# A change to a kernel

A Trainium2 kernel in Tile. Each change is traced through the code before it is run; then its result is given, and at the end why.

## The inputs

From the reference program:

~~~python
kernel_name = 'mk_conv_seq_d2_conv_nchw512_101b3e'
~~~

The reference program's inputs, by name, type and shape:

~~~text
x: float32 [8, 512, 32, 32]
L0_conv_gn_w: float32 [512]
L0_conv_gn_b: float32 [512]
L0_conv_qkv_w: float32 [1536, 512]
L0_conv_qkv_b: float32 [1536]
L0_conv_proj_w: float32 [512, 512]
L0_conv_proj_b: float32 [512]
L1_conv_wq: float32 [512, 512]
L1_conv_wk: float32 [512, 512]
L1_conv_wv: float32 [512, 512]
L1_conv_wo: float32 [512, 512]
L1_conv_ln_w: float32 [512]
L1_conv_ln_b: float32 [512]
~~~

## The kernel

This version passes the check below. Parts that the changes do not touch are left out, as marked.

~~~python
from contextlib import ExitStack
import concourse.bass as bass
import concourse.tile as tile
from concourse import mybir
from concourse.bass import ts
from concourse.masks import make_identity, make_lower_triangular
from concourse._compat import with_exitstack
F32 = mybir.dt.float32
BF16 = mybir.dt.bfloat16
I32 = mybir.dt.int32
AF = mybir.ActivationFunctionType
ALU = mybir.AluOpType
AX = mybir.AxisListType
PSUM = bass.MemoryType.PSUM
DRAM = bass.MemoryType.DRAM
P = 128
B = 8
C = 512
N = 1024
CT = C // P
NB = N // P
NH = 2
HALF = N // NH
HEADS = 8
HD = 64
NPAIR = HEADS // 2
GROUP = 16
TOP = 256
RT = TOP // P
GN_EPS = 1e-5
LN_EPS = 1e-5
QK_SCALE = HD ** -0.5
SEL_SCALE = C ** -0.5
CLIP = 80.0
XT = 4
ET = mybir.EngineType
ORDERED = {ET.PE, ET.DVE, ET.Activation, ET.Pool}
F32_MAX = 3.4028234663852886e38
RSQRT_GUESS = 0x5F3759DF
SLOT = """
# ... lines 41 to 46 left out
BATCH = """
# ... lines 48 to 59 left out
END = """
# ... lines 61 to 92 left out
def in_order(text):
    steps = []
    for word in text.split():
        name = word.rstrip("+-")
        ahead = word.count("+") - word.count("-")
        kind = name.rstrip("0123456789")
        steps.append((kind, ahead, int(name[len(kind):] or 0)))
    return steps
@with_exitstack
def attention_then_topk_attention(
# ... lines 103 to 115 left out
    woT: bass.AP,
    ln_w: bass.AP,
    ln_b: bass.AP,
    out: bass.AP,
):
    nc = tc.nc
    const = ctx.enter_context(tc.tile_pool(name="const", bufs=1))
    dram = ctx.enter_context(tc.tile_pool(name="dram", bufs=1, space=DRAM))
    x1_dram = [dram.tile([P, CT, N], F32, tag=f"x1d{b}", name=f"x1d{b}") for b in range(B)]
    ident = const.tile([P, P], F32, tag="ident", name="ident")
    make_identity(nc, ident)
    def vector_of(src, cols, name):
        t = const.tile([P, cols], F32, tag=name, name=name)
        nc.scalar.dma_start(t, src)
        return t
    def rsqrt(pool, ve, cols, name):
        y = pool.tile([P, cols], F32, tag="rs_y", name=f"rs_y_{name}")
        h = pool.tile([P, cols], I32, tag="rs_h", name=f"rs_h_{name}")
        nc.vector.tensor_scalar(h, ve.bitcast(I32), 1, None, ALU.logical_shift_right)
        nc.vector.tensor_scalar(y.bitcast(I32), h, -1, RSQRT_GUESS, ALU.mult, ALU.add)
        t = pool.tile([P, cols], F32, tag="rs_t", name=f"rs_t_{name}")
        for three in (3.0, 12.0, 768.0):
            nc.vector.tensor_mul(t, y, y)
            nc.vector.tensor_mul(t, t, ve)
            nc.vector.scalar_tensor_tensor(y, t, three, y, ALU.subtract, ALU.mult)
        return y, -1.0 / 8192.0
    xp = ctx.enter_context(tc.tile_pool(name="xp", bufs=1))
    wide = ctx.enter_context(tc.tile_pool(name="wide", bufs=1))
    keep_pool = ctx.enter_context(tc.tile_pool(name="r1", bufs=2))
    x_dram = [dram.tile([N, C], F32, tag=f"sx{b}", name=f"sx{b}") for b in range(B)]
    v_dram = [dram.tile([N, C], F32, tag=f"sv{b}", name=f"sv{b}") for b in range(B)]
    a_dram = [dram.tile([TOP, C], F32, tag=f"sa{b}", name=f"sa{b}") for b in range(B)]
    lw = vector_of(ln_w, CT, "lw")
    lb = vector_of(ln_b, CT, "lb")
    before = const.tile([P, P], F32, tag="before", name="before")
    iota_f = const.tile([P, TOP], F32, tag="iota_f", name="iota_f")
    token = const.tile([P, NB, 2], BF16, tag="token", name="token")
    def constants():
        make_lower_triangular(nc, before, val=1.0, diag=False)
        nc.gpsimd.iota(
            iota_f, pattern=[[1, TOP]], base=0, channel_multiplier=0,
            allow_small_or_imprecise_dtypes=True,
        )
        part = const.tile([P, 2, NB], F32, tag="part", name="part")
        nc.gpsimd.iota(
            part[:, 0, :], pattern=[[0, NB]], base=0, channel_multiplier=1,
            allow_small_or_imprecise_dtypes=True,
        )
        nc.gpsimd.iota(
            part[:, 1, :], pattern=[[P, NB]], base=0, channel_multiplier=0,
            allow_small_or_imprecise_dtypes=True,
        )
        nc.vector.tensor_copy(token, part.rearrange("p k a -> p a k"))
    def load_x1(b):
        if b % 2:
            t = pools["x2"].tile([P, CT, N], F32, tag="x2", name=f"x1_{b}")
        else:
            t = xp.tile([P, CT, N], F32, tag="x1", name=f"x1_{b}")
        for c in range(CT):
            nc.sync.dma_start(t[:, c, :], x1_dram[b][:, c, :])
        x1[b] = t
    def load_layer1():
        t = wide.tile([P, CT, 3 * C], F32, tag="w3", name="w1")
        for i, (name, src) in enumerate((("q", wqT), ("k", wkT), ("vo", None))):
            w[name] = t[:, :, ts(i, C)]
        load_x1(0)
        for name, src in (("q", wqT), ("k", wkT)):
            nc.sync.dma_start(w[name], src.rearrange("(k p) o -> p k o", p=P))
    tiles, pools, x1, w = {}, {"r1": keep_pool}, {}, {}
    def bank(key):
        if key not in tiles:
            tiles[key] = pools["g"].tile(
                [P, C], F32, tag="g", name="b_" + "_".join(map(str, key))
            )
        return tiles[key]
    def get(pool, key, shape, tag, bufs, dtype=F32):
        if key not in tiles:
            name = "_".join(map(str, key))
            tiles[key] = pools[pool].tile(shape, dtype, tag=tag, name=name, bufs=bufs)
        return tiles[key]
    def row(b, j):
        pt = bank(("pt", b, j))
        for c in range(CT):
            nc.tensor.transpose(pt[:, ts(c, P)], x1[b][:, c, ts(j, P)], ident)
    def square(b, j):
        norm = get("r1", ("norm", b), [P, NB], "norm", 2)
        sq = keep_pool.tile([P, C], F32, tag="sq", name=f"sq_{b}_{j}", bufs=1)
        nc.scalar.activation(sq, tiles["pt", b, j], AF.Square, accum_out=norm[:, j : j + 1])
    def keep_row(b, j):
        nc.scalar.copy(get("r1", ("xT", b, j), [P, C], "xT", XT), tiles["pt", b, j])
    def put(b, j):
        nc.scalar.dma_start(x_dram[b][ts(j, P), :], tiles["xT", b, j])
    def finite(b, _):
        norm = tiles["norm", b]
        fin = keep_pool.tile([P, NB], F32, tag="fin", name=f"fin_{b}")
        nc.vector.tensor_scalar(fin, norm, 0.0, F32_MAX, ALU.max, ALU.min)
        col = get("r1", ("col", b), [P, NB], "col", 2)
        nc.vector.scalar_tensor_tensor(col, norm, F32_MAX, fin, ALU.is_le, ALU.mult)
    def spread_row(b, j):
        pi = bank(("pi", b, j))
        for i in range(NB // 2):
            nb = j * (NB // 2) + i
            nc.tensor.transpose(
                pi[:, ts(i, P)], tiles["col", b][:, nb : nb + 1].broadcast_to([P, P]), ident
            )
    def imp(b, j):
        t = get("rp", ("imp", b), [P, N], "imp", 1)
        nc.scalar.copy(t[:, ts(j, HALF)], tiles["pi", b, j])
    def count(b, j):
        cnt = get("r1", ("count", b), [P, 3, NB], "count", 2)
        imps = tiles["imp", b]
        mine = tiles["col", b][:, j : j + 1]
        lo, hi = j * P, (j + 1) * P
        junk = tiles.get("junk")
        if junk is None:
            junk = pools["rp"].tile([P, N], F32, tag="junk", name=f"junk_{b}_{j}", bufs=1)
        if lo:
            nc.vector.tensor_scalar(
                junk[:, :lo], imps[:, :lo], mine, None, ALU.is_ge, ALU.add,
                accum_out=cnt[:, 0, j : j + 1],
            )
        else:
            nc.vector.memset(cnt[:, 0, 0:1], 0.0)
        nc.vector.tensor_scalar(
            junk[:, lo:], imps[:, lo:], mine, None, ALU.is_gt, ALU.add,
            accum_out=cnt[:, 1, j : j + 1],
        )
        nc.vector.scalar_tensor_tensor(
            junk[:, lo:hi], imps[:, lo:hi], mine, before, ALU.is_equal, ALU.mult,
            accum_out=cnt[:, 2, j : j + 1],
        )
    def vo(b, j):
        pv = bank(("pv", b, j))
        for k in range(CT):
            nc.tensor.matmul(
                pv, x1[b][:, k, ts(j, P)], w["vo"][:, k, :],
                start=(k == 0), stop=(k == CT - 1),
            )
    def vkeep(b, j):
        if ("V", b) not in tiles:
            if b % 3:
                tiles["V", b] = pools["up"].tile([P, NB, C], F32, tag=f"V{b % 3}", name=f"V_{b}")
            else:
                tiles["V", b] = xp.tile([P, CT, N], F32, tag="x0", name=f"V_{b}").rearrange(
                    "p c (a n) -> p (c a) n", n=C
                )
        V = tiles["V", b]
        nc.scalar.copy(V[:, j, :], tiles["pv", b, j])
    def vput(b, j):
        nc.scalar.dma_start(v_dram[b][ts(j, P), :], tiles["V", b][:, j, :])
    def place(b, _):
        cnt = tiles["count", b]
        t = get("rp", ("place", b), [P, NB], "place", 2)
        nc.vector.tensor_add(t, cnt[:, 0, :], cnt[:, 1, :])
        nc.vector.tensor_add(t, t, cnt[:, 2, :])
        nc.vector.tensor_copy(get("rp", ("at", b), [P, NB], "at", 4, mybir.dt.uint32), t)
    def pick(b, j):
        for i in range(NB // 2):
            nb = j * (NB // 2) + i
            t = get("rp", ("pick", b, nb), [P, TOP], "pick", NB, BF16)
            nc.vector.tensor_scalar(
                t, iota_f, tiles["place", b][:, nb : nb + 1], None, ALU.is_equal
            )
    def holder(b, _):
        pn = bank(("pn", b))
        for rb in range(RT):
            for nb in range(NB):
                nc.tensor.matmul(
                    pn[:, ts(rb, 2)], tiles["pick", b, nb][:, ts(rb, P)], token[:, nb, :],
                    start=(nb == 0), stop=(nb == NB - 1),
                )
    def who(b, _):
        f = pools["rp"].tile([P, RT], F32, tag="who", name=f"who_{b}")
        pn = tiles["pn", b][:, : 2 * RT].rearrange("p (r k) -> p r k", k=2)
        nc.vector.tensor_reduce(f, pn, AX.X, ALU.add)
        nc.vector.tensor_copy(get("rp", ("who", b), [P, RT], "holder", 2, mybir.dt.uint32), f)
    def gather(name, pool, src):
        def step(b, _):
            t = get(pool, (name, b), [P, RT, C], name, 2)
            for rb in range(RT):
                nc.gpsimd.indirect_dma_start(
                    t[:, rb, :], None, src[b][:, :],
                    bass.IndirectOffsetOnAxis(
                        ap=tiles["who", b][:, rb : rb + 1], axis=0
                    ),
                    bounds_check=N - 1, oob_is_err=False,
                )
        return step
    def selt(b, j):
        pt = bank(("st", b, j)).rearrange("p (a n) -> p a n", n=TOP)
        for a in range(2):
            for rb in range(RT):
                nc.tensor.transpose(
                    pt[:, a, ts(rb, P)], tiles["sel", b][:, rb, ts(2 * j + a, P)], ident
                )
    def selk(b, j):
        t = get("mp", ("selT", b), [P, CT, TOP], "selT", 1)
        nc.scalar.copy(
            t[:, 2 * j : 2 * j + 2, :],
            tiles["st", b, j].rearrange("p (a n) -> p a n", n=TOP),
        )
    def qk(b, i):
        which, rb = divmod(i, RT)
        pp = bank(("pp", b, i))
        for k in range(CT):
            nc.tensor.matmul(
                pp, tiles["selT", b][:, k, ts(rb, P)], w["qk"[which]][:, k, :],
                start=(k == 0), stop=(k == CT - 1),
            )
    def stats(b, i):
        bs = pools["mp"].tile([P, 6], F32, tag="bs", name=f"lbs_{b}_{i}", bufs=4)
        nc.vector.bn_stats(bs, tiles["pp", b, i])
        mv = get("mp", ("mv", b, i), [P, 2], "mv", 6)
        nc.vector.bn_aggr(mv, bs)
        nc.vector.tensor_scalar_add(
            get("mp", ("ve", b, i), [P, 1], "ve", 6), mv[:, 1:2], LN_EPS
        )
    def root(b, i):
        nc.scalar.activation(
            get("mp", ("sd", b, i), [P, 1], "sd", 6), tiles["ve", b, i], AF.Sqrt
        )
    def normal(b, i):
        which, rb = divmod(i, RT)
        ve, y = tiles["ve", b, i], tiles["sd", b, i]
        nc.vector.reciprocal(y, y)
        t = pools["mp"].tile([P, 1], F32, tag="nt", name=f"nt_{b}_{i}", bufs=4)
# ... lines 342 to 344 left out
        nc.vector.tensor_mul(t, t, y)
        rows_ = get("mp", ("rows", b, which), [P, RT, C], "rows", 2)
        nc.vector.tensor_scalar(
            rows_[:, rb, :], tiles["pp", b, i], tiles["mv", b, i][:, 0:1], t,
            ALU.subtract, ALU.mult,
        )
    def normt(b, i):
        which, c2 = divmod(i, CT // 2)
        pt = bank(("nt", b, i)).rearrange("p (a n) -> p a n", n=TOP)
        for a in range(2):
            for rb in range(RT):
                nc.tensor.transpose(
                    pt[:, a, ts(rb, P)],
                    tiles["rows", b, which][:, rb, ts(2 * c2 + a, P)], ident,
                )
    def scale(b, i):
        which, c2 = divmod(i, CT // 2)
        pt = tiles["nt", b, i].rearrange("p (a n) -> p a n", n=TOP)
        t = get("mp", ("t", b, which), [P, CT, TOP], "t" + "qk"[which], 1)
        for a in range(2):
            c = 2 * c2 + a
            if which == 0:
                nc.scalar.activation(
                    t[:, c, :], pt[:, a, :], AF.Identity,
                    bias=lb[:, c : c + 1], scale=lw[:, c : c + 1],
                )
            else:
                nc.vector.tensor_scalar(
                    t[:, c, :], pt[:, a, :], lw[:, c : c + 1], lb[:, c : c + 1],
                    ALU.mult, ALU.add,
                )
    def score(b, rb):
        if ("sc", b) not in tiles:
            bank(("sc", b))
        psc = tiles["sc", b].rearrange("p (a n) -> p a n", n=TOP)
        for k in range(CT):
            nc.tensor.matmul(
                psc[:, rb, :], tiles["t", b, 0][:, k, ts(rb, P)], tiles["t", b, 1][:, k, :],
                start=(k == 0), stop=(k == CT - 1),
            )
    def clip(b, _):
        psc = tiles["sc", b].rearrange("p (a n) -> p a n", n=TOP)
        fin = pools["mp"].tile([P, RT, TOP], F32, tag="sfin", name=f"sfin_{b}", bufs=1)
        nc.vector.tensor_scalar(fin, psc, 0.0, 0.0, ALU.mult, ALU.is_equal)
        s = get("mp", ("s", b), [P, RT, TOP], "s", 1)
        nc.vector.tensor_scalar(s, psc, SEL_SCALE, CLIP, ALU.mult, ALU.min)
        nc.vector.scalar_tensor_tensor(s, s, -CLIP, fin, ALU.max, ALU.mult)
        nc.vector.tensor_reduce(
            get("mp", ("nm", b), [P, RT], "nm", 2), s, AX.X, ALU.max, negate=True
        )
    def exp(b, _):
        s, den = tiles["s", b], get("mp", ("den", b), [P, RT], "den", 2)
        for rb in range(RT):
            nc.scalar.activation(
                s[:, rb, :], s[:, rb, :], AF.Exp, bias=tiles["nm", b][:, rb : rb + 1],
                accum_out=den[:, rb : rb + 1],
            )
    def inv(b, _):
        nc.vector.reciprocal(tiles["den", b], tiles["den", b])
    def probt(b, _):
        pt = bank(("ppt", b)).rearrange("p (a n) -> p a n", n=TOP)
        for jb in range(RT):
            for rb in range(RT):
                nc.tensor.transpose(
                    pt[:, jb, ts(rb, P)], tiles["s", b][:, rb, ts(jb, P)], ident
                )
    def probk(b, _):
        nc.scalar.copy(
            get("mp", ("sT", b), [P, RT, TOP], "sT", 1),
            tiles["ppt", b].rearrange("p (a n) -> p a n", n=TOP),
        )
    def att(b, rb):
        pa = bank(("pa", b, rb))
        for jb in range(RT):
            nc.tensor.matmul(
                pa, tiles["sT", b][:, jb, ts(rb, P)], tiles["vs", b][:, jb, :],
                start=(jb == 0), stop=(jb == RT - 1),
            )
    def attk(b, rb):
        t = get("mp", ("att", b), [P, RT, C], "att", 1)
        nc.vector.tensor_scalar_mul(
            t[:, rb, :], tiles["pa", b, rb], tiles["den", b][:, rb : rb + 1]
        )
    def attput(b, _):
        nc.sync.dma_start(
            a_dram[b].rearrange("(r p) c -> p r c", p=P), tiles["att", b]
        )
    def fetch(b, j):
        nc.gpsimd.indirect_dma_start(
            tiles["V", b][:, j, :], None, a_dram[b][:, :],
            bass.IndirectOffsetOnAxis(ap=tiles["at", b][:, j : j + 1], axis=0),
            bounds_check=TOP - 1, oob_is_err=False,
        )
    def residual(b, i):
        ct, hf = divmod(i, NH)
        t = get("op", ("y", b, i), [P, HALF], "y", 6)
        nc.sync.dma_start(t, x1_dram[b][:, ct, ts(hf, HALF)])
    def back(b, i):
        ct, hf = divmod(i, NH)
        po = bank(("po", b, i))
        for j in range(HALF // P):
            nc.tensor.transpose(
                po[:, ts(j, P)],
                tiles["V", b][:, hf * (HALF // P) + j, ts(ct, P)], ident,
            )
    def add(b, i):
        ct, hf = divmod(i, NH)
        y = tiles["y", b, i]
        nc.vector.tensor_add(y, tiles["po", b, i], y)
        nc.sync.dma_start(out[b, ts(ct, P), ts(hf, HALF)], y)
# ... lines 455 to 464 left out
    EARLY = {"row", "square", "keep", "put", "finite", "spread", "imp", "count", "vo", "vkeep", "vput"}
    def layer1():
        with ExitStack() as st:
            for name, bufs in (("x2", 1), ("rp", 2), ("up", 1), ("mp", 2), ("op", 3)):
                pools[name] = st.enter_context(tc.tile_pool(name=f"{name}_1", bufs=bufs))
            pools["g"] = st.enter_context(tc.tile_pool(name="ps_g1", bufs=8, space=PSUM))
# ... lines 471 to 482 left out
            with tc.manual_schedule(engines=ORDERED):
                for _ in range(4):
                    residual(*next(loads))
                for name, b, i in steps:
# ... lines 487 to 490 left out
                    if name == "add":
                        for one in [next(loads, None)]:
                            if one:
                                residual(*one)
    def layer0():
        with ExitStack() as st:
            qp = st.enter_context(tc.tile_pool(name="qp", bufs=2))
            wpool = st.enter_context(tc.tile_pool(name="w0", bufs=1))
            vp = st.enter_context(tc.tile_pool(name="vp", bufs=2))
            op = st.enter_context(tc.tile_pool(name="op0", bufs=NPAIR + 2))
            ep = st.enter_context(tc.tile_pool(name="ep", bufs=14))
            mp = st.enter_context(tc.tile_pool(name="mp0", bufs=1))
            ap = st.enter_context(tc.tile_pool(name="ap", bufs=2))
            rp = st.enter_context(tc.tile_pool(name="rp0", bufs=2))
            sp = st.enter_context(tc.tile_pool(name="sp", bufs=2))
            ps_m = st.enter_context(tc.tile_pool(name="ps_m", bufs=1, space=PSUM))
            ps_s = st.enter_context(tc.tile_pool(name="ps_s", bufs=2, space=PSUM))
            ps_a = st.enter_context(tc.tile_pool(name="ps_a", bufs=1, space=PSUM))
            ps_g = st.enter_context(tc.tile_pool(name="ps_g", bufs=1, space=PSUM))
            def load_x(b):
                t = xp.tile([P, CT, N], F32, tag=f"x{b % 2}", name=f"x_{b}")
                for c in range(CT):
                    nc.sync.dma_start(t[:, c, :], x[b, ts(c, P), :])
                return t
            hs = {0: load_x(0)}
            gw = vector_of(gn_w, CT, "gw")
            gb = vector_of(gn_b, CT, "gb")
            wqkv = wide.tile([P, CT, 3 * C], F32, tag="w3", name="wqkv")
            wsrc = qkv_wT.rearrange("(k p) o -> p k o", p=P)
            for part in range(3):
                nc.sync.dma_start(wqkv[:, :, ts(part, C)], wsrc[:, :, ts(part, C)])
            bqkv = vector_of(qkv_b, 3 * CT, "bqkv")
            wp = wpool.tile([P, CT, C], F32, tag="wp", name="wp")
            nc.sync.dma_start(wp, proj_wT.rearrange("(k p) o -> p k o", p=P))
            bp = vector_of(proj_b, CT, "bp")
            gmat = wpool.tile([P, P], F32, tag="gmat", name="gmat")
            g3 = gmat.rearrange("p (g j) -> p g j", j=GROUP)
            nc.gpsimd.memset(gmat, 1.0 / GROUP)
            nc.gpsimd.affine_select(
                out=g3, in_=g3, compare_op=ALU.is_ge, fill=0.0, base=0,
                pattern=[[-GROUP, P // GROUP], [0, GROUP]], channel_multiplier=1,
            )
            nc.gpsimd.affine_select(
                out=g3, in_=g3, compare_op=ALU.is_ge, fill=0.0, base=GROUP - 1,
                pattern=[[GROUP, P // GROUP], [0, GROUP]], channel_multiplier=-1,
            )
            ones0 = wpool.tile([P, P], F32, tag="ones0", name="ones0")
            nc.gpsimd.memset(ones0, 1.0)
            vs, qs, ks, os = {}, {}, {}, {}
            raw, high, sums, avs, dens, gns, groups, resid = {}, {}, {}, {}, {}, {}, {}, {}
            def norm_stats(b, c):
                if c == 0:
                    gns[b] = sp.tile([P, CT, 2], F32, tag="mv", name=f"mv_{b}")
                bs = sp.tile([P, NH, 6], F32, tag="bs", name=f"bs_{b}_{c}")
                for hf in range(NH):
                    nc.vector.bn_stats(bs[:, hf, :], hs[b][:, c, ts(hf, HALF)])
                nc.vector.bn_aggr(gns[b][:, c, :], bs)
            def mean_sum(b, pm):
                nc.tensor.matmul(pm[:, :CT], gmat, gns[b][:, :, 0], start=True, stop=True)
                groups[b] = pm
            def mean_take(b):
                gm = sp.tile([P, CT], F32, tag="gm", name=f"gm_{b}")
                nc.vector.tensor_copy(gm, groups[b][:, :CT])
                groups[b] = gm
            def spread_of(b):
                mv, gm = gns[b], groups[b]
                d = sp.tile([P, CT], F32, tag="gd", name=f"gd_{b}")
                nc.vector.tensor_sub(d, mv[:, :, 0], gm)
                nc.vector.tensor_mul(d, d, d)
                nc.vector.tensor_add(d, d, mv[:, :, 1])
                gns[b] = gm, d
            def variance_sum(b, pv):
                nc.tensor.matmul(pv[:, :CT], gmat, gns[b][1], start=True, stop=True)
                groups[b] = pv
            def variance_take(b):
                ve = sp.tile([P, CT], F32, tag="rs_ve", name=f"rs_ve_{b}")
                nc.vector.tensor_scalar_add(ve, groups[b][:, :CT], GN_EPS)
                groups[b] = ve
            def norm_factors(b):
                gm, (rstd, factor) = gns[b][0], rsqrt(sp, groups.pop(b), CT, f"gn{b}")
                sc = sp.tile([P, CT], F32, tag="gsc", name=f"gsc_{b}")
                nc.vector.scalar_tensor_tensor(sc, rstd, factor, gw, ALU.mult, ALU.mult)
                sh = sp.tile([P, CT], F32, tag="gsh", name=f"gsh_{b}")
                nc.vector.tensor_mul(sh, gm, sc)
                nc.vector.tensor_sub(sh, gb, sh)
                gns[b] = sc, sh
            def norm_apply(b, c):
                xt = hs[b]
                sc, sh = gns[b]
                nc.vector.tensor_scalar(
                    xt[:, c, :], xt[:, c, :], sc[:, c : c + 1], sh[:, c : c + 1],
                    ALU.mult, ALU.add,
                )
            NORM = {
                (-3, "max", 7): [(norm_stats, 0)], (-2, "div", 0): [(norm_stats, 1)],
                (-1, "div", 0): [(norm_stats, 2)], (0, "div", 0): [(norm_stats, 3)],
                (0, "neg", 0): [(mean_take,), (spread_of,)], (1, "neg", 0): [(variance_take,)],
                (2, "max", 7): [(norm_factors,)],
                (3, "sub", 5): [(norm_apply, c) for c in range(CT)],
            }
            NORM1 = {
                (-1, "max", 7): [(norm_stats, 0), (norm_stats, 1)],
                (0, "div", 0): [(norm_stats, 2)], (0, "sub", 5): [(norm_stats, 3)],
            }
            def norms(t, name, j):
                for b in {t // (NPAIR * NH) + 1, (t + 3) // (NPAIR * NH) + 1}:
                    at = t - (b - 1) * NPAIR * NH
                    if 0 < b < B:
                        todo = NORM.get((at, name, j), [])
                        if b == 1 and at <= 0 and name != "neg":
                            todo = NORM1.get((at, name, j), [])
                        for step, *which in todo:
                            step(b, *which)
            def project(p, which, hf):
                b, hp = divmod(p, NPAIR)
                all_ = (qs, ks)[which]
                ot = which * CT + hp
                def fill(pq):
                    for k in range(CT):
                        nc.tensor.matmul(
                            pq, wqkv[:, k, ts(ot, P)], hs[b][:, k, ts(hf, HALF)],
                            start=(k == 0), stop=(k == CT - 1),
                        )
                def empty(pq):
                    if hf == 0:
                        all_[p] = qp.tile([P, N], F32, tag="qk"[which], name=f"{'qk'[which]}_{p}")
                    nc.scalar.activation(
                        all_[p][:, ts(hf, HALF)], pq, AF.Identity, bias=bqkv[:, ot : ot + 1],
                    )
                return fill, empty
            def v_tokens(m, part):
                b, hm = divmod(m, NPAIR // 2)
                def fill(pv):
                    for j in range(2):
                        for k in range(CT):
                            nc.tensor.matmul(
                                pv[:, ts(j, 2 * P)], hs[b][:, k, ts(2 * part + j, P)],
                                wqkv[:, k, 2 * C + hm * 2 * P : 2 * C + (hm + 1) * 2 * P],
                                start=(k == 0), stop=(k == CT - 1),
                            )
                def empty(pv):
                    if part == 0:
                        vs[m] = vp.tile([P, NB, 2 * P], F32, tag="v", name=f"v_{m}")
                    nc.scalar.copy(
                        vs[m][:, ts(part, 2), :], pv.rearrange("p (a c) -> p a c", c=2 * P)
                    )
                return fill, empty
            def project_out(b, mt, hf):
                def fill(po):
                    for k in range(CT):
                        nc.tensor.matmul(
                            po, wp[:, k, ts(mt, P)], os[b * NPAIR + k][:, ts(hf, HALF)],
                            start=(k == 0), stop=(k == CT - 1),
                        )
                def empty(po):
                    xr = resid.pop((b, mt, hf))
                    nc.vector.scalar_tensor_tensor(
                        xr, po, pb[:, mt : mt + 1], xr, ALU.add, ALU.add,
                    )
                    nc.sync.dma_start(x1_dram[b][:, mt, ts(hf, HALF)], xr)
                return fill, empty
            def load_residual(b, mt, hf):
                xr = rp.tile([P, HALF], F32, tag="xr", name=f"xr_{b}_{mt}_{hf}")
                nc.sync.dma_start(xr, x[b, ts(mt, P), ts(hf, HALF)])
                resid[b, mt, hf] = xr
            pb = wpool.tile([P, CT], F32, tag="pb", name="pb")
            def bias_out(mt):
                def fill(pt):
                    for k in range(CT):
                        nc.tensor.matmul(
                            pt[:, :1], wp[:, k, ts(mt, P)],
                            bqkv[:, 2 * CT + k : 2 * CT + k + 1],
                            start=(k == 0), stop=(k == CT - 1),
                        )
                def empty(pt):
                    nc.vector.tensor_add(pb[:, mt : mt + 1], pt[:, :1], bp[:, mt : mt + 1])
                return fill, empty
            PAIRS = B * NPAIR
            UNITS = PAIRS * NH
            def side(t):
                todo = []
                p, hf = divmod(t, NH)
                b, at = divmod(t, NPAIR * NH)
                m, part = divmod(t, 2 * NH)
                if hf == 0 and p + 1 < PAIRS:
                    todo += [project(p + 1, 1, h) for h in range(NH)]
                if hf == 1 and p + 2 < PAIRS:
                    todo += [project(p + 2, 0, h) for h in range(NH)]
                if m + 1 < PAIRS // 2:
                    todo.append(v_tokens(m + 1, part))
                if 1 <= at <= CT:
                    if b:
                        todo += [project_out(b - 1, at - 1, h) for h in range(NH)]
                    else:
                        todo.append(bias_out(at - 1))
                if t == UNITS - 3:
                    todo += [turned_values(mt) for mt in range(CT)] + [joint(0)]
                if t == UNITS - 2:
                    todo += [joint(c) for c in range(1, CT)] + [token_rows(j) for j in range(2)]
                if t == UNITS - 1:
                    todo += [token_rows(j) for j in range(2, 7)]
                return todo
            def turned_values(mt):
                def fill(pt):
                    for c in range(CT):
                        nc.tensor.transpose(pt[:, ts(c, P)], pair[:, c, ts(mt, P)], ident)
                def empty(pt):
                    if mt == 0:
                        tiles["wvn"] = vp.tile([P, NB, 2 * P], F32, tag="v", name="wvn").rearrange(
                            "p (m a) c -> p m (a c)", m=CT
                        )
                    nc.scalar.copy(tiles["wvn"][:, mt, :], pt)
                pair = tiles["pair"]
                return fill, empty
            def joint(c):
                def fill(pt):
                    for mt in range(CT):
                        nc.tensor.matmul(
                            pt, tiles["wvn"][:, mt, ts(c, P)], tiles["pair"][:, mt, C:],
                            start=(mt == 0), stop=(mt == CT - 1),
                        )
                def empty(pt):
                    nc.scalar.copy(w["vo"][:, c, :], pt)
                return fill, empty
            def token_rows(j):
                def fill(pt):
                    tiles["pt", 0, j] = pt
                    row(0, j)
                def empty(pt):
                    square(0, j)
                    keep_row(0, j)
                    put(0, j)
                return fill, empty
            def token_values(j):
                def fill(pv):
                    tiles["pv", 0, j] = pv
                    vo(0, j)
                def empty(pv):
                    vkeep(0, j)
                    vput(0, j)
                return fill, empty
            sides, banks = {}, {}
            def fill(t, i):
                if t not in sides:
                    sides[t] = side(t)
                if i < len(sides[t]):
                    banks[t, i] = ps_g.tile([P, HALF], F32, tag="g", name=f"g_{t}_{i}")
                    sides[t][i][0](banks[t, i])
            def empty(t, i):
                if (t, i) in banks:
                    sides[t][i][1](banks.pop((t, i)))
            def scores(t, j):
                p, hf = divmod(t, NH)
                sc = ps_s.tile([P, 2, HALF], F32, tag="s", name=f"sc_{t}_{j}")
# ... lines 745 to 751 left out
                raw[t, j] = ep.tile([P, 2, HALF], F32, tag="e", name=f"e_{t}_{j}")
            def keep(t, j):
                nc.scalar.copy(raw[t, j], banks["s", t, j])
            def highest(t, j):
                if j == 1:
                    high[t] = mp.tile([P, 2, HALF], F32, tag="high", name=f"high_{t}")
                nc.vector.tensor_tensor(
                    high[t], banks["s", t, j], raw[t, 0] if j == 1 else high[t], ALU.max
                )
            def turn(t, _):
                m = high.pop(t).rearrange("p a n -> p (a n)")
                pt = ps_s.tile([P, 2 * HALF // P, P], F32, tag="s", name=f"pt_{t}")
                for i in range(2 * HALF // P):
                    nc.tensor.transpose(pt[:, i, :], m[:, ts(i, P)], ident)
                banks["t", t] = pt
            def negate(t, _):
                nm = sp.tile([P, 2 * HALF // P], F32, tag="nm", name=f"nm_{t}")
                nc.vector.tensor_reduce(nm, banks.pop(("t", t)), AX.X, ALU.max, negate=True)
                high[t] = nm
            def spread(t, _):
                nm = high.pop(t)
                ns = ps_m.tile([P, 2, HALF], F32, tag="m", name=f"ns_{t}")
# ... lines 774 to 779 left out
            def shift(t, j):
                nc.vector.tensor_tensor(raw[t, j], raw[t, j], high[t], ALU.add)
            def exponential(t, j):
                nc.scalar.activation(raw[t, j], raw[t, j], AF.Exp, scale=QK_SCALE)
            def add(t, j):
                if j == 1:
                    sums[t] = ap.tile([P, 2, HALF], F32, tag="es", name=f"es_{t}", bufs=1)
                nc.gpsimd.tensor_add(sums[t], raw[t, 0] if j == 1 else sums[t], raw[t, j])
            def values(t, j):
                p, hf = divmod(t, NH)
                if j == FIRST:
                    avs[t] = ps_a.tile([P, HALF], F32, tag="av", name=f"av_{t}")
# ... lines 792 to 798 left out
            def total(t, _):
                den = ps_s.tile([P, 2, HALF], F32, tag="s", name=f"den_{t}")
                b, at = divmod(t, NPAIR * NH)
                if b + 1 < B and at < 2:
                    (mean_sum, variance_sum)[at](b + 1, den[:, 1, :])
                es = sums.pop(t)
                for hh in range(2):
                    nc.tensor.matmul(
                        den[HD * hh : HD * hh + HD, 0, :], ones0[:, :HD], es[:, hh, :],
                        start=True, stop=True,
                    )
                dens[t] = den
            def take(t, _):
                ri = ap.tile([P, HALF], F32, tag="ri", name=f"ri_{t}")
                nc.scalar.copy(ri, dens[t][:, 0, :])
                dens[t] = ri
            def invert(t, _):
                nc.vector.reciprocal(dens[t], dens[t])
            def divide(t, _):
                p, hf = divmod(t, NH)
                if hf == 0:
                    os[p] = op.tile([P, N], F32, tag="o", name=f"o_{p}")
                nc.vector.tensor_mul(os[p][:, ts(hf, HALF)], avs.pop(t), dens.pop(t))
            STEPS = {
                "sc": scores, "keep": keep, "max": highest, "turn": turn, "neg": negate,
                "spread": spread, "sub": shift, "exp": exponential, "add": add, "val": values,
                "den": total, "take": take, "inv": invert, "div": divide,
                "fill": fill, "empty": empty,
            }
            order = in_order(SLOT)
            by_age = sorted(
                (-ahead, i, j) for i, (name, ahead, j) in enumerate(order) if name == "val"
            )
            FIRST, LAST = by_age[0][2], by_age[-1][2]
            last = []
            def also(step):
                if len(last) % 3 == 2:
                    pt = ps_g.tile([P, HALF], F32, tag="g", name=f"last_{len(last)}")
                else:
                    pt = ps_s.tile([P, 2, HALF], F32, tag="s", name=f"last_{len(last)}")[:, 0, :]
                step[0](pt)
                last.append((step[1], pt))
                if len(last) > 1:
                    last[-2][0](last[-2][1])
            def importance(j):
                def fill(pi):
                    tiles["pi", 0, j] = pi
                    spread_row(0, j)
                return fill, lambda pi: imp(0, j)
            def spare(name):
                return ep.tile([P, 2, HALF], F32, tag="e", name=name).rearrange("p a n -> p (a n)")
            def count_first(j):
                tiles["junk"] = spare(f"junk_{j}")
                count(0, j)
                del tiles["junk"]
            def begin_layer1():
                also(token_rows(7))
                also(token_values(0))
                finite(0, 0)
                also(token_values(1))
                tiles["imp", 0] = spare("imp_0")
                also(importance(0))
                also(importance(1))
                also(token_values(2))
                count_first(0)
                count_first(1)
                total(UNITS - 1, 0)
            def finish():
                outs = [(mt, hf) for hf in range(NH) for mt in range(CT)]
                for i, one in enumerate(outs):
                    load_residual(B - 1, *one)
                    also(project_out(B - 1, *one))
                    if i < 5:
                        also(token_values(3 + i))
                    if i < 6:
                        count_first(2 + i)
                last[-1][0](last[-1][1])
            with tc.manual_schedule(engines=ORDERED):
                for c in range(CT):
                    norm_stats(0, c)
                mean_sum(0, ps_g.tile([P, HALF], F32, tag="g", name="pm_0"))
                mean_take(0)
                spread_of(0)
                variance_sum(0, ps_g.tile([P, HALF], F32, tag="g", name="pv_0"))
                variance_take(0)
                norm_factors(0)
                for c in range(CT):
                    norm_apply(0, c)
                first = [project(0, which, hf) for which in (1, 0) for hf in range(NH)]
                first += [v_tokens(0, part) for part in range(2 * NH)]
                first += [project(1, 0, hf) for hf in range(NH)]
                for i, (begin, end) in enumerate(first):
                    pt = ps_g.tile([P, HALF], F32, tag="g", name=f"first_{i}")
                    begin(pt)
                    end(pt)
                for t in range(-1, UNITS + 1):
                    b, at = divmod(t, NPAIR * NH)
                    if t == -1:
                        hs[1] = load_x(1)
                    if 0 <= t and at == CT + 1 and b + 2 < B:
                        hs[b + 2] = load_x(b + 2)
                    if b == B - 1 and at == 0:
                        pair = tiles["pair"] = xp.tile([P, CT, N], F32, tag="x0", name="pair")
                        for i, src in enumerate((wvT, woT)):
                            nc.sync.dma_start(
                                pair[:, :, ts(i, C)], src.rearrange("(k p) o -> p k o", p=P)
                            )
                    if t == 2:
                        constants()
                    if t == UNITS - 3:
                        load_layer1()
                    if 0 < b < B and 1 <= at <= CT:
                        for hf in range(NH):
                            load_residual(b - 1, at - 1, hf)
                    for name, ahead, j in order:
                        if 0 <= t + ahead < UNITS and (name, t) != ("den", UNITS - 1):
                            STEPS[name](t + ahead, j)
                        norms(t, name, j)
                    if t == UNITS - 1:
                        begin_layer1()
                finish()
    layer0()
    layer1()
def kernel(**inputs):
# ... lines 923 to 927 left out
    def whole(a):
        return _np.ascontiguousarray(a)
    def columns(a):
        return whole(_np.reshape(a, (-1, P)).T)
    i = {name: _np.asarray(a) for name, a in inputs.items()}
    laid = {
# ... lines 934 to 944 left out
        "woT": whole(i["L1_conv_wo"].T),
        "ln_w": columns(i["L1_conv_ln_w"]),
        "ln_b": columns(i["L1_conv_ln_b"]),
    }
    nc = _bacc.Bacc("TRN2", target_bir_lowering=False, num_devices=1)
    arrays, args = {}, []
    for name, a in laid.items():
        arrays[f"in_{name}_dram"] = a
        args.append(
            nc.dram_tensor(f"in_{name}_dram", a.shape, _mybir.dt.from_np(a.dtype), kind="ExternalInput").ap()
        )
    args.append(nc.dram_tensor("out_0_dram", (B, C, N), F32, kind="ExternalOutput").ap())
# ... lines 957 to 961 left out
~~~

## The check

Each version is built for the chip and then run in the instruction-level simulator with its race detector on. The run must end, and the outputs must be finite and agree with the reference within bounds. A version can fail by a data race, a semaphore race, a deadlock, NaN or inf, wrong values, a read of memory that it has not written, or a refusal by the build. The simulator fills memory that was never written with NaN and refuses most reads of bytes that still belong to an earlier tile. Tile gives a tile its slot at its first write; tiles of one tag take their slots in the order in which the code first writes them, while other ready work may be reordered; a deadlock over slots is found when the kernel is built.

## Change 1, to the kernel above

~~~diff
--- before.py
+++ after.py
@@ -145,12 +145,12 @@
     x_dram = [dram.tile([N, C], F32, tag=f"sx{b}", name=f"sx{b}") for b in range(B)]
     v_dram = [dram.tile([N, C], F32, tag=f"sv{b}", name=f"sv{b}") for b in range(B)]
     a_dram = [dram.tile([TOP, C], F32, tag=f"sa{b}", name=f"sa{b}") for b in range(B)]
-    lw = vector_of(ln_w, CT, "lw")
-    lb = vector_of(ln_b, CT, "lb")
     before = const.tile([P, P], F32, tag="before", name="before")
     iota_f = const.tile([P, TOP], F32, tag="iota_f", name="iota_f")
     token = const.tile([P, NB, 2], BF16, tag="token", name="token")
     def constants():
+        w["ln_w"] = vector_of(ln_w, CT, "lw")
+        w["ln_b"] = vector_of(ln_b, CT, "lb")
         make_lower_triangular(nc, before, val=1.0, diag=False)
         nc.gpsimd.iota(
             iota_f, pattern=[[1, TOP]], base=0, channel_multiplier=0,
@@ -366,11 +366,11 @@
             if which == 0:
                 nc.scalar.activation(
                     t[:, c, :], pt[:, a, :], AF.Identity,
-                    bias=lb[:, c : c + 1], scale=lw[:, c : c + 1],
+                    bias=w["ln_b"][:, c : c + 1], scale=w["ln_w"][:, c : c + 1],
                 )
             else:
                 nc.vector.tensor_scalar(
-                    t[:, c, :], pt[:, a, :], lw[:, c : c + 1], lb[:, c : c + 1],
+                    t[:, c, :], pt[:, a, :], w["ln_w"][:, c : c + 1], w["ln_b"][:, c : c + 1],
                     ALU.mult, ALU.add,
                 )
     def score(b, rb):
@@ -517,7 +517,7 @@
             gb = vector_of(gn_b, CT, "gb")
             wqkv = wide.tile([P, CT, 3 * C], F32, tag="w3", name="wqkv")
             wsrc = qkv_wT.rearrange("(k p) o -> p k o", p=P)
-            for part in range(3):
+            for part in (1, 0, 2):
                 nc.sync.dma_start(wqkv[:, :, ts(part, C)], wsrc[:, :, ts(part, C)])
             bqkv = vector_of(qkv_b, 3 * CT, "bqkv")
             wp = wpool.tile([P, CT, C], F32, tag="wp", name="wp")
@@ -589,15 +589,17 @@
                 (3, "sub", 5): [(norm_apply, c) for c in range(CT)],
             }
             NORM1 = {
-                (-1, "max", 7): [(norm_stats, 0), (norm_stats, 1)],
-                (0, "div", 0): [(norm_stats, 2)], (0, "sub", 5): [(norm_stats, 3)],
+                (-1, "max", 3): [(norm_stats, 0), (norm_stats, 1)],
+                (-1, "max", 7): [(norm_stats, 2), (norm_stats, 3)],
+                (3, "div", 0): [(norm_apply, 0)], (3, "sub", 5): [(norm_apply, 1)],
+                (3, "sub", 6): [(norm_apply, 2)], (3, "max", 7): [(norm_apply, 3)],
             }
             def norms(t, name, j):
                 for b in {t // (NPAIR * NH) + 1, (t + 3) // (NPAIR * NH) + 1}:
                     at = t - (b - 1) * NPAIR * NH
                     if 0 < b < B:
                         todo = NORM.get((at, name, j), [])
-                        if b == 1 and at <= 0 and name != "neg":
+                        if b == 1 and name != "neg" and at != 2:
                             todo = NORM1.get((at, name, j), [])
                         for step, *which in todo:
                             step(b, *which)
@@ -649,21 +651,30 @@
                     )
                     nc.sync.dma_start(x1_dram[b][:, mt, ts(hf, HALF)], xr)
                 return fill, empty
-            def load_residual(b, mt, hf):
-                xr = rp.tile([P, HALF], F32, tag="xr", name=f"xr_{b}_{mt}_{hf}")
+            def load_residual(b, mt, hf, xr=None):
+                if xr is None:
+                    xr = rp.tile([P, HALF], F32, tag="xr", name=f"xr_{b}_{mt}_{hf}")
                 nc.sync.dma_start(xr, x[b, ts(mt, P), ts(hf, HALF)])
                 resid[b, mt, hf] = xr
             pb = wpool.tile([P, CT], F32, tag="pb", name="pb")
-            def bias_out(mt):
+            def bias_row():
                 def fill(pt):
                     for k in range(CT):
                         nc.tensor.matmul(
-                            pt[:, :1], wp[:, k, ts(mt, P)],
-                            bqkv[:, 2 * CT + k : 2 * CT + k + 1],
-                            start=(k == 0), stop=(k == CT - 1),
+                            pt, bqkv[:, 2 * CT + k : 2 * CT + k + 1].broadcast_to([P, P]),
+                            wp[:, k, :], start=(k == 0), stop=(k == CT - 1),
                         )
                 def empty(pt):
-                    nc.vector.tensor_add(pb[:, mt : mt + 1], pt[:, :1], bp[:, mt : mt + 1])
+                    resid["row"] = rp.tile([P, C], F32, tag="xr", name="bias_row")
+                    nc.scalar.copy(resid["row"], pt)
+                return fill, empty
+            def bias_columns():
+                def fill(pt):
+                    row_ = resid.pop("row")
+                    for mt in range(CT):
+                        nc.tensor.transpose(pt[:, ts(mt, P)], row_[:, ts(mt, P)], ident)
+                def empty(pt):
+                    nc.vector.tensor_add(pb, pt.rearrange("p (m q) -> p m q", q=P)[:, :, 0], bp)
                 return fill, empty
             PAIRS = B * NPAIR
             UNITS = PAIRS * NH
@@ -674,22 +685,34 @@
                 m, part = divmod(t, 2 * NH)
                 if hf == 0 and p + 1 < PAIRS:
                     todo += [project(p + 1, 1, h) for h in range(NH)]
+                if t == 0:
+                    todo = [v_tokens(0, 2), v_tokens(0, 3)] + todo + [project(1, 0, 0)]
+                    return todo
+                if t == 1:
+                    todo += [project(1, 0, 1), v_tokens(1, 0)]
                 if hf == 1 and p + 2 < PAIRS:
                     todo += [project(p + 2, 0, h) for h in range(NH)]
                 if m + 1 < PAIRS // 2:
                     todo.append(v_tokens(m + 1, part))
-                if 1 <= at <= CT:
-                    if b:
-                        todo += [project_out(b - 1, at - 1, h) for h in range(NH)]
-                    else:
-                        todo.append(bias_out(at - 1))
+                if b and 1 <= at <= CT:
+                    todo += [project_out(b - 1, at - 1, h) for h in range(NH)]
+                if 2 <= t <= 3:
+                    todo.append((bias_row, bias_columns)[t - 2]())
+                if t == UNITS - 4:
+                    held.append(todo.pop(1))
+                    todo = [
+                        todo[0], todo[1], turned_values(0), todo[2], turned_values(1),
+                        turned_values(2),
+                    ]
                 if t == UNITS - 3:
-                    todo += [turned_values(mt) for mt in range(CT)] + [joint(0)]
+                    todo += [held.pop(), turned_values(3)] + [joint(c) for c in range(3)]
                 if t == UNITS - 2:
-                    todo += [joint(c) for c in range(1, CT)] + [token_rows(j) for j in range(2)]
+                    todo += [joint(3)] + [token_values(j) for j in range(3)] + [token_rows(0)]
                 if t == UNITS - 1:
-                    todo += [token_rows(j) for j in range(2, 7)]
+                    todo += [token_values(3), token_values(4)]
+                    todo += [project_out(B - 1, mt, 0) for mt in range(3)]
                 return todo
+            held = []
             def turned_values(mt):
                 def fill(pt):
                     for c in range(CT):
@@ -851,27 +874,31 @@
                 tiles["junk"] = spare(f"junk_{j}")
                 count(0, j)
                 del tiles["junk"]
+            outs = [(CT - 1, 0)] + [(mt, 1) for mt in range(CT)]
             def begin_layer1():
-                also(token_rows(7))
-                also(token_values(0))
+                for one in outs[:2]:
+                    load_residual(B - 1, *one)
+                for one in (
+                    token_rows(3), token_rows(4), token_values(5), token_rows(5), token_rows(6),
+                    token_rows(7), token_values(6),
+                ):
+                    also(one)
                 finite(0, 0)
-                also(token_values(1))
                 tiles["imp", 0] = spare("imp_0")
                 also(importance(0))
                 also(importance(1))
-                also(token_values(2))
-                count_first(0)
-                count_first(1)
+                for j in range(2):
+                    count_first(j)
                 total(UNITS - 1, 0)
             def finish():
-                outs = [(mt, hf) for hf in range(NH) for mt in range(CT)]
                 for i, one in enumerate(outs):
-                    load_residual(B - 1, *one)
+                    if i > 1:
+                        load_residual(B - 1, *one, spare(f"xr_last_{3 + i}")[:, :HALF])
                     also(project_out(B - 1, *one))
-                    if i < 5:
-                        also(token_values(3 + i))
-                    if i < 6:
-                        count_first(2 + i)
+                    count_first(2 + i)
+                    if i == 0:
+                        also(token_values(7))
+                count_first(7)
                 last[-1][0](last[-1][1])
             with tc.manual_schedule(engines=ORDERED):
                 for c in range(CT):
@@ -884,13 +911,26 @@
                 norm_factors(0)
                 for c in range(CT):
                     norm_apply(0, c)
-                first = [project(0, which, hf) for which in (1, 0) for hf in range(NH)]
-                first += [v_tokens(0, part) for part in range(2 * NH)]
-                first += [project(1, 0, hf) for hf in range(NH)]
-                for i, (begin, end) in enumerate(first):
-                    pt = ps_g.tile([P, HALF], F32, tag="g", name=f"first_{i}")
-                    begin(pt)
-                    end(pt)
+                FIRST_STEPS = {
+                    ("sc", 1): project(0, 0, 1), ("sc", 3): v_tokens(0, 0), ("sc", 5): v_tokens(0, 1),
+                    ("keep", 0): "empty", ("keep", 3): "empty", ("keep", 4): "empty",
+                }
+                pending = []
+                def first(step):
+                    if step == "empty":
+                        end, pt = pending.pop(0)
+                        end(pt)
+                    else:
+                        pool, tag = ((ps_g, "g"), (ps_a, "av"))[len(firsts) % 2]
+                        firsts.append(step)
+                        pt = pool.tile([P, HALF], F32, tag=tag, name=f"first_{len(firsts)}")
+                        step[0](pt)
+                        pending.append((step[1], pt))
+                firsts = []
+                for step in (
+                    project(0, 1, 0), project(0, 0, 0), "empty", project(0, 1, 1), "empty", "empty",
+                ):
+                    first(step)
                 for t in range(-1, UNITS + 1):
                     b, at = divmod(t, NPAIR * NH)
                     if t == -1:
@@ -910,10 +950,22 @@
                     if 0 < b < B and 1 <= at <= CT:
                         for hf in range(NH):
                             load_residual(b - 1, at - 1, hf)
+                    if t == UNITS - 1:
+                        for mt in range(3):
+                            load_residual(B - 1, mt, 0, spare(f"xr_last_{mt}")[:, :HALF])
                     for name, ahead, j in order:
                         if 0 <= t + ahead < UNITS and (name, t) != ("den", UNITS - 1):
                             STEPS[name](t + ahead, j)
+                        if t == -1 and (name, j) in FIRST_STEPS:
+                            first(FIRST_STEPS[name, j])
                         norms(t, name, j)
+                        if t == UNITS - 4 and name == "empty" and j == 4:
+                            fill(t, 5)
+                        if t == UNITS - 4 and (name, j) == ("exp", 6):
+                            empty(t, 5)
+                        if t == UNITS - 1 and (name, j) == ("fill", 1):
+                            also(token_rows(1))
+                            also(token_rows(2))
                     if t == UNITS - 1:
                         begin_layer1()
                 finish()
~~~

### Trace

1. The hunks, in order.
 - `lw`/`lb` loads move into `constants()` and are kept as `w["ln_w"]`, `w["ln_b"]` (const pool, tags lw and lb). `scale` reads them there.
 - The `wqkv` parts load as 1, 0, 2.
 - `NORM1` and the test in `norms` change: stats and apply of `hs[1]`.
 - `load_residual` takes an optional tile. `bias_out` becomes `bias_row` plus `bias_columns` (tag xr, ps_g).
 - `side` is redistributed for t = 0, 1, 2, 3, 60, 61, 62, 63; list `held` is new.
 - `begin_layer1`, `finish` and `outs` are reordered (`last`, ps_s, ps_g, ep tag e).
 - The prologue becomes `FIRST_STEPS` with `first` (ps_g tag g, ps_a tag av).
 - The main loop gains residual loads into `spare` tiles, a sixth fill/empty at t = 60, and two `also` calls at t = 63.

2. `w["ln_w"]`: who writes it before `scale`? `constants()` runs at t == 2, and `scale` belongs to layer 1, traced after `layer0()`. The dict `w` exists before layer0 starts, and `load_layer1` adds only q, k and vo. The names do not collide. The weight parts still cover 0, 1 and 2.

3. `norms` for b = 1. At t = -1 the set is {0, 1}, so b = 1 and at = -1: stats 0, 1 at max 3, then stats 2, 3 at max 7. `hs[1] = load_x(1)` is traced at the start of t = -1. At t = 0 and t = 1, "neg" still uses `NORM` (`mean_take`, `variance_take`); at = 2 keeps `norm_factors`. At t = 3 the four applies are spread over div, sub 5, sub 6 and max 7. Does any reader come sooner? `v_tokens(2, 0)` is in side(4), so it follows unless a fill runs ahead; SLOT is left out, so that stays unresolved.

4. Bias. `bias_row` multiplies a [128, 1] column broadcast to [P, P] by `wp[:, k, :]`, giving [128, 512] fp32, exactly one 2 KiB bank. Each row equals the bias row. `bias_columns` transposes four 128-column blocks, so column 0 of block mt, partition q, holds entry mt*128+q. The add reads that [P, 4] view from PSUM and `bp` from SBUF: one PSUM input, legal on VectorE. It is in side(3); `pb` is first used from t = 9. `row_` comes from tag xr with 2 buffers, and no residual is live at t = 2, 3. Closed.

5. Side counts. t = 0: 2+2+1 = 5. t = 1: project(1,0,1), v_tokens(1,0), two projects, v_tokens(1,1) = 5. t = 60: the list is [k0, k1, o0, o1]; `pop(1)` holds k1, and the new list has six entries, the sixth served by `fill(t, 5)`/`empty(t, 5)`. t = 61: held, turned 3, joint 0..2 = 5. t = 62: 5; t = 63: 5. Nothing is dropped. `v_tokens(0, 2)` and `(0, 3)` now run in slot 0; their place against the "val" steps is in the omitted SLOT.

6. The held projection reads `wqkv` and `hs[7]`, and `load_layer1()` traces the successors' DMA writes (tags w3 and x1, one buffer each). Can that lock? Those DMAs are on SP, which is not in `ORDERED`. The held matmuls are fill 0, ahead of `joint(0)`'s empty, the first ordered writer of `w1`, and ahead of `vo(0, 0)`. No ordered work before them is shown to need the new tiles.

7. `V_0` reuses x0 after `pair`; joint(3), its last reader, is index 0 of slot 62, and `token_values(0)` follows. Closed.

8. `project_out(7, mt, 0)` in slot 63 reads `os[31][:, :512]`, from `divide(62)`. "den" is skipped at t = 63 and `total(63)` is called after that slot, so take, inv and div must run one slot behind: `divide(62)` lies in slot 63, position omitted. No finding rests on it.

9. Now `also`. It runs `step[0](pt)`, appends, and then `last[-2][0](last[-2][1])`. So each call empties the previous step, and the newest stays pending. At t = 63, rows 1 and 2 make length 2, with row 2 pending in ps_s. `begin_layer1` continues: row 3 (g) empties row 2, row 4 (s), values 5 (s), row 5 (g), row 6 (s), row 7 (s), values 6 (g). Row 7's `square(0, 7)` is issued when values 6 is added, so all eight `norm` columns have been issued before `finite(0, 0)`: row 0 in slot 62, rows 1 to 7 here. That part closes.

10. Next: `tiles["imp", 0] = spare("imp_0")`, a fresh [P, 1024] tile of tag e. `also(importance(0))` transposes into its bank and empties values 6. `also(importance(1))` transposes and empties importance 0: `imp(0, 0)` writes columns 0..511. `imp(0, 1)`, the writer of columns 512..1023, is still pending in `last[-1]`.

11. Does anything empty it before the counts? Before the change, `also(token_values(2))` stood between `also(importance(1))` and `count_first(0)`, and that call issued `imp(0, 1)`. The diff removes it. Now `for j in range(2): count_first(j)` follows directly. `total(UNITS - 1, 0)` does not touch `last`. The next `also` is in `finish()`, after slot 64.

12. What does `count(0, 0)` read? lo = 0, so `nc.vector.tensor_scalar(junk[:, lo:], imps[:, lo:], mine, ...)` covers `imps[:, 0:1024]`, 512 columns of it without a writer traced so far. `count(0, 1)` reads `imps[:, 128:1024]`, the same half. Can dependency tracking rescue it? The write is later in program order, so it can only be made to wait for these reads, never to precede them. DVE and Activation are in `ORDERED` as well. The tile's bytes in columns 512..1023 are unwritten under this name; the slot last held another `e` tile. This happens on every schedule.

13. The rest, briefly. `finish` has five `outs`; counts 2..6 follow each projection and count 7 comes at the end. The first `also` there issues `imp(0, 1)` before `count_first(2)`, so those counts are sound. Residual (3,0) and (0,1) use tag xr, the others spare tiles.

14. Weighing: the unresolved positions in SLOT (steps 3, 5, 8) are only possible faults. The read of half of `imp_0` is certain and comes at the first two counts. A bad rank would follow as wrong values, but the read of unwritten bytes is met first. The forecast is a refused or NaN-filled read of memory not written under this tile.

Verdict before the run: it reads memory that it has not written, or goes out of bounds (chance of passing: 3 in 100).

### Result

The version read memory that it had not written, or went out of bounds.

~~~text
RuntimeError: Attempt to read data for sbuf tensor imp_0_10300 (id: 1099) accessed memory that's potentially conflicting with
  - e_62_4_9894 (line 775, id: 1054)
~~~

## Trying a fix

Steps 10 to 12 found this: `imp_0` is read while `imp(0, 1)` is still pending, and the unwritten half still belongs to `e_62_4`. One `also` must precede `count_first(0)`; moving `token_values(7)` there from `finish` supplies it without a second emptying.

~~~diff
--- before.py
+++ after.py
@@ -888,4 +888,5 @@
                 also(importance(0))
                 also(importance(1))
+                also(token_values(7))
                 for j in range(2):
                     count_first(j)
@@ -897,6 +898,4 @@
                     also(project_out(B - 1, *one))
                     count_first(2 + i)
-                    if i == 0:
-                        also(token_values(7))
                 count_first(7)
                 last[-1][0](last[-1][1])
~~~

Both halves of `imp_0` are now written before the first count. `token_values(7)` is entry 11 of `last`, so it takes the `ps_g` bank that values 6 left at importance 0; `total` takes the bank of importance 0, emptied already. Values 7 is emptied by the first projection in `finish`. The order of tag e tiles is unchanged. A hidden fault in later code or in left-out lines remains the main risk. Chance of passing: 88 in 100.

The patched version passed the check.

The run confirms that the read is now ordered and that no later fault shows in the simulator; the patched version was not run on a chip. The patch cures the fault and gives up only the late place of `token_values(7)`. "One `also` must precede" is too strict: what must precede is the write `imp(0, 1)`, by whatever call. Moving up the first projection of `finish` would also issue that write; of `os` it reads columns 0..511 of `os[28]` to `os[31]`, the last of which `divide(62)` writes. That variant was not run.

## Why change 1 failed

The rule is the check's: it refuses most reads of bytes that still belong to an earlier tile, this one among them. The body of `also` makes it bite, since a step's copy-out waits for the next call. In the earlier kernel a further `also` before the first count protected the read. A chip would meet the fault too (not run): the counts for blocks 0 and 1 would compare against old `e` data, and the ranks would be unreliable.

The trace in hindsight. The forecast was right, and steps 10 to 12 decided it. Step 12's remark that the slot held another `e` tile was borne out. One small slip: step 1 lists the values of t at which `side` changes and leaves out t = 4, where `bias_out(3)` is gone; the forecast does not rest on it.

Steps 3, 5 and 8 leaned on the omitted SLOT. Step 8's one-slot lag does follow from the printed skip of `den` at t = 63, the later call of `total(UNITS - 1, 0)` and the loop's end at t = `UNITS`; only the place of `divide(62)` inside slot 63 is open. The failing result does not settle the point of step 3. The patched version keeps those lines and passes, which closes them for the simulator only.

To carry over. When calls of a helper that defers each step's copy-out until its next call are removed or reordered, list which copy-out is still pending at every direct reader that follows, and check that the reader's whole range has been written by then.
